# Moving the output add of all but the last batch from VectorE to GpSimd, and splitting the last batch's gating, add and store into four single-tile steps

A Trainium2 kernel in raw Bass, reviewed for correctness before it was run.

## The reference

~~~python
import numpy as np
import jax
import jax.numpy as jnp
def _softmax(x, axis=-1):
    return jax.nn.softmax(x, axis=axis)
def _gelu(x):
    return jax.nn.gelu(x, approximate=True)
def _silu(x):
    return jax.nn.silu(x)
def _sigmoid(x):
    return jax.nn.sigmoid(x)
def _layernorm(x, axis=-1, eps=1e-05):
    m = jnp.mean(x, axis=axis, keepdims=True)
    v = jnp.var(x, axis=axis, keepdims=True)
    return (x - m) / jnp.sqrt(v + eps)
def _scatter_add(tgt, idx, src, axis=0):
    return tgt.at[idx].add(src)
def _segment_sum(src, seg, n):
    return jax.ops.segment_sum(src, seg, n)
kernel_name = 'mk_prb_d1_jaxref_r4_1e4857'
def setup_inputs(seed: int=0):
    np.random.seed(seed)
    _w = jnp.asarray
    def _L0_attn_setup():
        import jax, jax.numpy as jnp
        import numpy as np
        IN_DIM = 256
        OUT_DIM = 256
        key = jax.random.key(seed)
        ks = jax.random.split(key, 7)
        B, S = (4, 512)
        x = jax.random.normal(ks[0], (B, S, IN_DIM), dtype=jnp.float32)
        s = 1.0 / np.sqrt(IN_DIM)
        Wk = jax.random.uniform(ks[1], (OUT_DIM, IN_DIM), minval=-s, maxval=s, dtype=jnp.float32)
        Wq = jax.random.uniform(ks[2], (OUT_DIM, IN_DIM), minval=-s, maxval=s, dtype=jnp.float32)
        Wv = jax.random.uniform(ks[3], (OUT_DIM, IN_DIM), minval=-s, maxval=s, dtype=jnp.float32)
        bk = jax.random.uniform(ks[4], (OUT_DIM,), minval=-s, maxval=s, dtype=jnp.float32)
        bq = jax.random.uniform(ks[5], (OUT_DIM,), minval=-s, maxval=s, dtype=jnp.float32)
        bv = jax.random.uniform(ks[6], (OUT_DIM,), minval=-s, maxval=s, dtype=jnp.float32)
        return {'x': x, 'Wk': Wk, 'bk': bk, 'Wq': Wq, 'bq': bq, 'Wv': Wv, 'bv': bv}
    _L0_attn_in = _L0_attn_setup()
    def _L0_ffn_setup():
        import jax, jax.numpy as jnp
        import numpy as np
        DIM = 256
        def _reference_tuple_inner(x, W_r, W_k, W_v, mu_r, mu_k):
            B, T, C = x.shape
            x_prev = jnp.concatenate([jnp.zeros((B, 1, C), x.dtype), x[:, :-1, :]], axis=1)
            xr = mu_r * x + (1.0 - mu_r) * x_prev
            xk = mu_k * x + (1.0 - mu_k) * x_prev
            r = jax.nn.sigmoid(jnp.einsum('btc,dc->btd', xr, W_r))
            k = jnp.einsum('btc,dc->btd', xk, W_k)
            k_act = jnp.square(jax.nn.relu(k))
            out = r * jnp.einsum('btc,dc->btd', k_act, W_v)
            new_state = x[:, -1, :]
            return (out, new_state)
        key = jax.random.key(seed)
        ks = jax.random.split(key, 6)
        B, T, C = (8, 512, DIM)
        x = jax.random.normal(ks[0], (B, T, C), dtype=jnp.float32)
        s = 1.0 / np.sqrt(C)
        W_r = jax.random.uniform(ks[1], (C, C), jnp.float32, -s, s)
        W_k = jax.random.uniform(ks[2], (C, C), jnp.float32, -s, s)
        W_v = jax.random.uniform(ks[3], (C, C), jnp.float32, -s, s)
        mu_r = jax.random.uniform(ks[4], (C,), jnp.float32)
        mu_k = jax.random.uniform(ks[5], (C,), jnp.float32)
        return {'x': x, 'W_r': W_r, 'W_k': W_k, 'W_v': W_v, 'mu_r': mu_r, 'mu_k': mu_k}
    _L0_ffn_in = _L0_ffn_setup()
    _d = {'L0_attn_x': _L0_attn_in['x'], 'L0_attn_Wk': _L0_attn_in['Wk'], 'L0_attn_bk': _L0_attn_in['bk'], 'L0_attn_Wq': _L0_attn_in['Wq'], 'L0_attn_bq': _L0_attn_in['bq'], 'L0_attn_Wv': _L0_attn_in['Wv'], 'L0_attn_bv': _L0_attn_in['bv'], 'L0_ffn_W_r': _L0_ffn_in['W_r'], 'L0_ffn_W_k': _L0_ffn_in['W_k'], 'L0_ffn_W_v': _L0_ffn_in['W_v'], 'L0_ffn_mu_r': _L0_ffn_in['mu_r'], 'L0_ffn_mu_k': _L0_ffn_in['mu_k']}
    _x0 = _d['L0_attn_x']
    _d['L0_attn_x'] = jax.random.normal(jax.random.fold_in(jax.random.key(seed), 1), (16, 512, 256), dtype=_x0.dtype)
    del _x0
    return _d
def reference(L0_attn_x, L0_attn_Wk, L0_attn_bk, L0_attn_Wq, L0_attn_bq, L0_attn_Wv, L0_attn_bv, L0_ffn_W_r, L0_ffn_W_k, L0_ffn_W_v, L0_ffn_mu_r, L0_ffn_mu_k):
    def _L0_attn_ref(x, Wk, bk, Wq, bq, Wv, bv):
        import jax, jax.numpy as jnp
        import numpy as np
        IN_DIM = 256
        OUT_DIM = 256
        k = jnp.einsum('bsi,oi->bso', x, Wk) + bk
        q = jnp.einsum('bsi,oi->bso', x, Wq) + bq
        v = jnp.einsum('bsi,oi->bso', x, Wv) + bv
        d = k.shape[-1]
        scores = jnp.einsum('bqd,bkd->bqk', q, k) * d ** (-0.5)
        S = x.shape[1]
        causal = jnp.tril(jnp.ones((S, S), dtype=bool))
        scores = jnp.where(causal, scores, -jnp.inf)
        attn = jax.nn.softmax(scores, axis=-1)
        return jnp.einsum('bqk,bkd->bqd', attn, v)
    def _L0_ffn_ref(x, W_r, W_k, W_v, mu_r, mu_k):
        import jax, jax.numpy as jnp
        import numpy as np
        DIM = 256
        def _reference_tuple_inner(x, W_r, W_k, W_v, mu_r, mu_k):
            B, T, C = x.shape
            x_prev = jnp.concatenate([jnp.zeros((B, 1, C), x.dtype), x[:, :-1, :]], axis=1)
            xr = mu_r * x + (1.0 - mu_r) * x_prev
            xk = mu_k * x + (1.0 - mu_k) * x_prev
            r = jax.nn.sigmoid(jnp.einsum('btc,dc->btd', xr, W_r))
            k = jnp.einsum('btc,dc->btd', xk, W_k)
            k_act = jnp.square(jax.nn.relu(k))
            out = r * jnp.einsum('btc,dc->btd', k_act, W_v)
            new_state = x[:, -1, :]
            return (out, new_state)
        return _reference_tuple_inner(x, W_r, W_k, W_v, mu_r, mu_k)[0]
    x = L0_attn_x
    xn = _layernorm(x, axis=-1)
    x = x + _L0_attn_ref(xn, L0_attn_Wk, L0_attn_bk, L0_attn_Wq, L0_attn_bq, L0_attn_Wv, L0_attn_bv) + _L0_ffn_ref(xn, L0_ffn_W_r, L0_ffn_W_k, L0_ffn_W_v, L0_ffn_mu_r, L0_ffn_mu_k)
    return x
_drawn_inputs = setup_inputs
def setup_inputs(seed=0):
    import zlib
    import numpy as np
    out = dict(_drawn_inputs(seed))
    spreads = {}
    factors = {'L0_attn_bk': 64.0, 'L0_attn_bq': 37.212, 'L0_ffn_W_r': 3.182, 'L0_ffn_mu_r': 6.403}
    for name, (base, spread) in spreads.items():
        noise = np.random.default_rng([zlib.crc32(name.encode()), seed]).standard_normal(out[name].shape)
        drawn = base * np.exp(spread * noise) if base else spread * noise
        out[name] = jnp.asarray(drawn.astype(out[name].dtype))
    for name, factor in factors.items():
        out[name] = (out[name] * factor).astype(out[name].dtype)
    return out
~~~

## The kernel before

This version passed the check below.

~~~python
import concourse.bass as bass
from concourse import mybir
from contextlib import ExitStack
def attention_and_channel_mix_kernel(nc, x, Wk, bk, Wq, bq, Wv, bv, Wr, Wkf, Wvf, mu_r, mu_k, out):
    F32 = mybir.dt.float32
    F32R = mybir.dt.float32r
    ALU = mybir.AluOpType
    ACT = mybir.ActivationFunctionType
    AX = mybir.AxisListType
    B, S, D = x.shape
    P = 128
    NT = S // P
    NC = D // P
    EPS = 1e-5
    UNIT = float(D) ** -0.5
    MASKED = -1e30
    PAIR = 2 * D
    WARM_UP = 6
    LOOP = (1, B - 2)
    PROB_AT = {3: 0, 2: 512, 0: 896, 1: 1024}
    PROB_COLS = 1280
    PROB_GROUPS = ((0, 512), (512, 1024), (1024, 1280))
    PROB_TILES = ((3,), (2, 0), (1,))
    SCORES = {3: (0, 0), 2: (1, 0), 1: (2, 0), 0: (2, 256)}
    SCORE_ORDER = (3, 2, 1, 0)
    XT_BANK = (3, 4)
    T_BANK = (5, 4)
    KEY_BANK = (5, 6)
    PROB_BANK = (7, 0, 1)
    GATE_BANK = (2, 3)
    ATTN_BANK = (4, 5)
    FFN_BANK = (6, 7)
    V_BANK = (6, 7)
    ctx = ExitStack()
    with ctx:
        def sb(name, shape, dt=F32):
            return ctx.enter_context(nc.sbuf_tensor(name, shape, dt))
        def sem(name):
            return ctx.enter_context(nc.semaphore(name))
        x_all = sb("x_all", [P, B, NT, D])
        xn = sb("xn", [P, NT, D])
        xT = sb("xT", [P, NC, S + 2])
        x_hi, x_lo = sb("x_hi", [P, NC, S], F32R), sb("x_lo", [P, NC, S], F32R)
        x_first, t_first = sb("x_first", [P, NC, P]), sb("t_first", [P, NC, P])
        diff = sb("diff", [P, NC, S])
        mixk, mixr = sb("mixk", [P, NC, S]), sb("mixr", [P, NC, S])
        mixk_hi, mixk_lo = sb("mixk_hi", [P, NC, S], F32R), sb("mixk_lo", [P, NC, S], F32R)
        mixr_hi, mixr_lo = sb("mixr_hi", [P, NC, S], F32R), sb("mixr_lo", [P, NC, S], F32R)
        t_hi, t_lo = sb("t_hi", [P, NC, S], F32R), sb("t_lo", [P, NC, S], F32R)
        v_hi, v_lo = sb("v_hi", [P, NT, D], F32R), sb("v_lo", [P, NT, D], F32R)
        probs = sb("probs", [P, PROB_COLS])
        pT_hi, pT_lo = sb("pT_hi", [P, PROB_COLS], F32R), sb("pT_lo", [P, PROB_COLS], F32R)
        relu = sb("relu", [P, NC, S])
        act = sb("act", [P, NC, S])
        act_hi, act_lo = sb("act_hi", [P, NC, S], F32R), sb("act_lo", [P, NC, S], F32R)
        gate = sb("gate", [P, NT, D])
        attn = sb("attn", [P, NT, D])
        ffn = sb("ffn", [P, NT, D])
        y = sb("y", [P, NT, D])
        stats = sb("stats", [P, NT, 6])
        mv = sb("mv", [P, NT, 2])
        var_eps, rstd = sb("var_eps", [P, NT]), sb("rstd", [P, NT])
        neg_half = sb("neg_half", [P, NT])
        neg_max, row_sum, inv_sum = sb("neg_max", [P, NT]), sb("row_sum", [P, NT]), sb("inv_sum", [P, NT])
        ident = sb("ident", [P, P])
        mask = sb("mask", [P, 2 * P])
        raw = {n: sb(f"raw_{n}", [P, NC, D]) for n in ("q", "k", "v")}
        raw.update({"r": ffn[:, 0:2, :], "vf": ffn[:, 2:4, :], "kf": y[:, 0:2, :]})
        QKV = {"q": 0, "k": 1, "v": 2}
        bias, shift = sb("bias", [P, 3, NC]), sb("shift", [P, 3, NC])
        row_total, neg_mean_w = sb("row_total", [P, 3, NC]), sb("neg_mean_w", [P, 3, NC])
        mu = {n: sb(f"mu_{n}", [P, NC]) for n in ("r", "k")}
        scratch = {"q": gate[:, 0:2, :], "k": gate[:, 2:4, :], "v": attn[:, 0:2, :]}
        w_hi = {n: sb(f"w_hi_{n}", [P, NC, D], F32R) for n in ("m", "v", "kf", "r", "vf")}
        w_lo = {n: sb(f"w_lo_{n}", [P, NC, D], F32R) for n in ("m", "v", "kf", "r", "vf")}
        psum = ctx.enter_context(nc.psum_tensor("psum", [P, 8, 512], F32))
        def tile_of(banks, i):
            return psum[:, banks[i // 2], (i % 2) * D:(i % 2 + 1) * D]
        def score_tile(i, cols):
            bank, at = SCORES[i]
            return psum[:, bank, at:at + cols]
        def f32(ap):
            return ap.bitcast(F32)
        x_loaded = sem("x_loaded")
        x0_loaded = [sem(f"x0_loaded_{h}") for h in range(2)]
        y_stored = sem("y_stored")
        w_loaded = {n: sem(f"w_loaded_{n}") for n in ("q", "k", "v", "kf", "r", "vf")}
        b_loaded = {n: sem(f"b_loaded_{n}") for n in ("q", "k", "v")}
        mu_loaded = sem("mu_loaded")
        consts_ready, zeroed = sem("consts_ready"), sem("zeroed")
        stats_ready, mv_ready = sem("stats_ready"), sem("mv_ready")
        var_ready, rstd_ready = sem("var_ready"), sem("rstd_ready")
        xn_ready = sem("xn_ready")
        xT_ready = sem("xT_ready")
        xT_copied, x_hi_ready, x_lo_ready = sem("xT_copied"), sem("x_hi_ready"), sem("x_lo_ready")
        diff_ready = sem("diff_ready")
        mixk_ready, mixk_hi_ready, mixk_lo_ready = sem("mixk_ready"), sem("mixk_hi_ready"), sem("mixk_lo_ready")
        mixr_ready, mixr_hi_ready, mixr_lo_ready = sem("mixr_ready"), sem("mixr_hi_ready"), sem("mixr_lo_ready")
        t_ready, t_hi_ready, t_lo_ready = sem("t_ready"), sem("t_hi_ready"), sem("t_lo_ready")
        v_ready, v_hi_ready, v_lo_ready = sem("v_ready"), sem("v_hi_ready"), sem("v_lo_ready")
        masked = sem("masked")
        scores_ready, max_ready, exp_ready = sem("scores_ready"), sem("max_ready"), sem("exp_ready")
        pT_ready, pT_hi_ready, pT_lo_ready = sem("pT_ready"), sem("pT_hi_ready"), sem("pT_lo_ready")
        inv_ready = sem("inv_ready")
        attn_ready, attn_added = sem("attn_ready"), sem("attn_added")
        key_ready, relu_ready = sem("key_ready"), sem("relu_ready")
        act_ready, act_hi_ready, act_lo_ready = sem("act_ready"), sem("act_hi_ready"), sem("act_lo_ready")
        gate_ready, tanh_ready = sem("gate_ready"), sem("tanh_ready")
        ffn_ready, ffn_gated = sem("ffn_ready"), sem("ffn_gated")
        y_ready = sem("y_ready")
        total_ready, mean_ready, shift_ready = sem("total_ready"), sem("mean_ready"), sem("shift_ready")
        w_shifted = {n: sem(f"w_shifted_{n}") for n in ("q", "k", "v")}
        w_ready, w_hi_ready, w_lo_ready = sem("w_ready"), sem("w_hi_ready"), sem("w_lo_ready")
        w_whole_ready, mix_w_lo_ready = sem("w_whole_ready"), sem("mix_w_lo_ready")
        W_BANK = {"kf": 0, "m": 5, "v": 6, "r": 1, "vf": 2}
        W_SCALE = {"m": 1.0, "v": 1.0, "kf": 1.0, "r": 1.0, "vf": 0.5}
        W_AT = {n: i + 1 for i, n in enumerate(W_BANK)}
        LO_AT = {"m": 1, "v": 2}
        MIX_AT = {"kf": 1, "r": 2, "vf": 3}
        block = ctx.enter_context(nc.Block())
        x_v = x.rearrange("b (t p) d -> b p t d", p=P)
        out_v = out.rearrange("b (t p) d -> b p t d", p=P)
        @block.sync
        def _(sp):
            for h in range(2):
                sp.dma_start(x_all[:, 0, 2 * h:2 * h + 2, :], x_v[0, :, 2 * h:2 * h + 2, :]).then_inc(x0_loaded[h], 16)
            def load_w(n, w_in):
                sp.dma_start(raw[n][:, :, :], w_in.rearrange("(o p) c -> p o c", p=P)).then_inc(w_loaded[n], 16)
            load_w("kf", Wkf)
            load_w("v", Wv)
            load_w("r", Wr)
            load_w("vf", Wvf)
            sp.dma_start(x_all[:, 1, :, :], x_v[1]).then_inc(x_loaded, 16)
            def turn(b, load, halves=1):
                if load:
                    sp.wait_ge(x_loaded, 16 * b + 16)
                    sp.dma_start(x_all[:, b + 2, :, :], x_v[b + 2]).then_inc(x_loaded, 16)
                k = NT // halves
                for h in range(halves):
                    sp.wait_ge(y_ready, 2 * b + 2 - (halves - 1 - h))
                    sp.dma_start(out_v[b, :, h * k:(h + 1) * k, :], y[:, h * k:(h + 1) * k, :]).then_inc(y_stored, 16)
            turn(0, load=True)
            with sp.Fori(*LOOP) as b:
                turn(b, load=True)
            turn(B - 2, load=False)
            turn(B - 1, load=False, halves=2)
            sp.wait_ge(y_stored, 16 * (B + 1))
        @block.tensor
        def _(pe):
            def three_passes(dst, parts):
                ops = []
                for (s_hi, s_lo), (m_hi, m_lo) in parts:
                    ops += [(s_hi, m_hi), (s_hi, m_lo), (s_lo, m_hi)]
                for n, (s, m) in enumerate(ops):
                    last = nc.tensor.matmul(dst, s, m, start=(n == 0), stop=(n == len(ops) - 1))
                return last
            def halves(hi, lo, c, cols):
                return hi[:, c, cols], lo[:, c, cols]
            def transpose_x(b, first=False):
                pe.wait_ge(xn_ready, 4 * b + 4)
                if not first:
                    pe.wait_ge(tanh_ready, 2 * b - 2)
                for c in range(NC):
                    for i in range(NT):
                        last = nc.tensor.transpose(psum[:, XT_BANK[c], i * P:(i + 1) * P],
                                                   xn[:, i, c * P:(c + 1) * P], ident[:, :])
                    last.then_inc(xT_ready, 1)
            def project_t(b, first=False):
                pe.wait_ge(x_lo_ready, 2 * b + 2)
                pe.wait_ge(x_hi_ready, 2 * b + 2)
                for d in range(NC):
                    if not first:
                        pe.wait_ge(attn_added, 4 * b - 2 + 2 * d)
                    elif d == 1:
                        pe.wait_ge(xT_copied, NC)
                    three_passes(psum[:, T_BANK[d], :], [
                        (halves(w_hi["m"], w_lo["m"], c, slice(d * P, (d + 1) * P)), halves(x_hi, x_lo, c, slice(0, S)))
                        for c in range(NC)]).then_inc(t_ready, 1)
            def project_v(b, first=False):
                for i in range(NT):
                    if i % 2 == 0 and not first:
                        pe.wait_ge(ffn_gated, 2 * b - 1 + i // 2)
                    last = three_passes(tile_of(V_BANK, i), [
                        (halves(x_hi, x_lo, c, slice(i * P, (i + 1) * P)), halves(w_hi["v"], w_lo["v"], c, slice(0, D)))
                        for c in range(NC)])
                    if i % 2 == 1:
                        last.then_inc(v_ready, 1)
            def transpose_w(n):
                for c in range(NC):
                    for o in range(NC):
                        last = nc.tensor.transpose(psum[:, W_BANK[n], c * D + o * P:c * D + (o + 1) * P],
                                                   raw[n][:, o, c * P:(c + 1) * P], ident[:, :])
                last.then_inc(w_ready, 1)
            pe.wait_ge(zeroed, 1)
            for _ in range(WARM_UP):
                nc.tensor.matmul(psum[:, 7, 0:2 * P], probs[:, 0:P], probs[:, 0:2 * P], start=True, stop=True)
            pe.wait_ge(consts_ready, 4)
            pe.wait_ge(w_loaded["kf"], 16)
            transpose_w("kf")
            pe.wait_ge(w_shifted["q"], 2)
            pe.wait_ge(w_shifted["k"], 2)
            for c in range(NC):
                for o in range(NC):
                    last = nc.tensor.matmul(psum[:, W_BANK["m"], c * D:(c + 1) * D], raw["k"][:, o, c * P:(c + 1) * P],
                                            raw["q"][:, o, :], start=(o == 0), stop=(o == NC - 1))
            last.then_inc(w_ready, 1)
            transpose_x(0, first=True)
            pe.wait_ge(w_shifted["v"], 2)
            transpose_w("v")
            for n in ("r", "vf"):
                pe.wait_ge(w_loaded[n], 16)
                transpose_w(n)
            pe.wait_ge(w_lo_ready, LO_AT["m"])
            project_t(0, first=True)
            pe.wait_ge(w_lo_ready, LO_AT["v"])
            project_v(0, first=True)
            def turn(b, following, first=False):
                pe.wait_ge(t_lo_ready, 2 * b + 2)
                for i in SCORE_ORDER:
                    if first and i > 0:
                        pe.wait_ge(w_whole_ready, 4 - i)
                    if i == 1:
                        pe.wait_ge(tanh_ready, 2 * b)
                    if i > 0:
                        last = three_passes(score_tile(i, (i + 1) * P), [
                            (halves(x_hi, x_lo, c, slice(i * P, (i + 1) * P)), halves(t_hi, t_lo, c, slice(0, (i + 1) * P)))
                            for c in range(NC)])
                    else:
                        for c in range(NC):
                            last = nc.tensor.matmul(score_tile(0, P), x_first[:, c, :], t_first[:, c, :],
                                                    start=(c == 0), stop=(c == NC - 1))
                    if i != 1:
                        last.then_inc(scores_ready, 1)
                if following:
                    transpose_x(b + 1)
                if first:
                    pe.wait_ge(mix_w_lo_ready, MIX_AT["kf"])
                pe.wait_ge(mixk_lo_ready, b + 1)
                pe.wait_ge(v_lo_ready, 2 * b + 1)
                for o in range(NC):
                    three_passes(psum[:, KEY_BANK[o], :], [
                        (halves(w_hi["kf"], w_lo["kf"], c, slice(o * P, (o + 1) * P)), halves(mixk_hi, mixk_lo, c, slice(0, S)))
                        for c in range(NC)]).then_inc(key_ready, 1)
                pe.wait_ge(v_lo_ready, 2 * b + 2)
                for g, tiles in enumerate(PROB_TILES):
                    if g == 0:
                        pe.wait_ge(exp_ready, 4 * b + 1)
                    if g == 1:
                        pe.wait_ge(exp_ready, 4 * b + 4)
                    for i in tiles:
                        for j in range(i + 1):
                            at = PROB_AT[i] + j * P
                            last = nc.tensor.transpose(psum[:, PROB_BANK[g], at % 512:at % 512 + P],
                                                       probs[:, at:at + P], ident[:, :])
                    last.then_inc(pT_ready, 1)
                if first:
                    pe.wait_ge(mix_w_lo_ready, MIX_AT["r"])
                pe.wait_ge(mixr_lo_ready, b + 1)
                for i in range(NT):
                    if following and i == 2:
                        pe.wait_ge(x_hi_ready, 2 * b + 3)
                    last = three_passes(tile_of(GATE_BANK, i), [
                        (halves(mixr_hi, mixr_lo, c, slice(i * P, (i + 1) * P)), halves(w_hi["r"], w_lo["r"], c, slice(0, D)))
                        for c in range(NC)])
                    if i % 2 == 1:
                        last.then_inc(gate_ready, 1)
                if following:
                    pe.wait_ge(x_hi_ready, 2 * b + 4)
                pe.wait_ge(relu_ready, 2 * b + 2)
                for n, i in enumerate((3, 2, 0, 1)):
                    if i > 0:
                        pe.wait_ge(pT_lo_ready, 3 * b + (3, 2, 1)[i - 1])
                    last = three_passes(tile_of(ATTN_BANK, i), [
                        ((pT_hi[:, PROB_AT[i] + j * P:PROB_AT[i] + (j + 1) * P], pT_lo[:, PROB_AT[i] + j * P:PROB_AT[i] + (j + 1) * P]),
                         (v_hi[:, j, :], v_lo[:, j, :])) for j in range(i + 1)])
                    if n % 2 == 1:
                        last.then_inc(attn_ready, 1)
                if first:
                    pe.wait_ge(mix_w_lo_ready, MIX_AT["vf"])
                pe.wait_ge(act_lo_ready, 2 * b + 2)
                for i in range(NT):
                    last = three_passes(tile_of(FFN_BANK, i), [
                        (halves(act_hi, act_lo, c, slice(i * P, (i + 1) * P)), halves(w_hi["vf"], w_lo["vf"], c, slice(0, D)))
                        for c in range(NC)])
                    if i % 2 == 1:
                        last.then_inc(ffn_ready, 1)
                if following:
                    project_t(b + 1)
                    project_v(b + 1)
            turn(0, True, first=True)
            with pe.Fori(*LOOP) as b:
                turn(b, True)
            turn(B - 2, True)
            turn(B - 1, False)
        @block.scalar
        def _(sc):
            for n, w_in in (("q", Wq), ("k", Wk)):
                sc.dma_start(raw[n][:, :, :], w_in.rearrange("(o p) c -> p o c", p=P)).then_inc(w_loaded[n], 16)
            sc.preload_act_table(ACT.Exp)
            for n in ("q", "k", "v"):
                sc.wait_ge(w_loaded[n], 16)
                for o in range(NC):
                    nc.scalar.activation(scratch[n][:, o, :], raw[n][:, o, :], ACT.Copy,
                                         accum_out=row_total[:, QKV[n], o:o + 1]).then_inc(total_ready, 1)
            def whole_x(c):
                nc.scalar.activation(x_first[:, c, :], psum[:, XT_BANK[c], 0:P], ACT.Copy, bias=UNIT)
                nc.scalar.activation(xT[:, c, 1:S + 1], psum[:, XT_BANK[c], :], ACT.Copy).then_inc(xT_copied, 1)
            def upper_x(c):
                nc.scalar.activation(x_hi[:, c, :], psum[:, XT_BANK[c], :], ACT.Copy, bias=UNIT).then_inc(x_hi_ready, 1)
            def copy_x(b):
                sc.wait_ge(mixr_ready, b)
                for c in range(NC):
                    sc.wait_ge(xT_ready, 2 * b + c + 1)
                    whole_x(c)
                    upper_x(c)
            def upper_mix(b, src, dst, src_ready, dst_ready, read):
                sc.wait_ge(src_ready, b + 1)
                sc.wait_ge(read, 2 * b)
                nc.scalar.activation(dst[:, :, :], src[:, :, :], ACT.Copy).then_inc(dst_ready, 1)
            def upper_t(b):
                for d in range(NC):
                    sc.wait_ge(t_ready, 2 * b + d + 1)
                    nc.scalar.activation(t_first[:, d, :], psum[:, T_BANK[d], 0:P], ACT.Copy)
                    nc.scalar.activation(t_hi[:, d, :], psum[:, T_BANK[d], :], ACT.Copy).then_inc(t_hi_ready, 1)
            def upper_v(b):
                for h in range(2):
                    sc.wait_ge(v_ready, 2 * b + h + 1)
                    nc.scalar.activation(v_hi[:, 2 * h:2 * h + 2, :], psum[:, V_BANK[h], :].rearrange("p (t d) -> p t d", d=D),
                                         ACT.Copy).then_inc(v_hi_ready, 1)
            def upper_w(n):
                sc.wait_ge(w_ready, W_AT[n])
                nc.scalar.activation(w_hi[n][:, :, :], psum[:, W_BANK[n], :].rearrange("p (c o) -> p c o", o=D),
                                     ACT.Copy, scale=W_SCALE[n]).then_inc(w_hi_ready, 1)
            def whole_w(n):
                nc.scalar.activation(raw[n][:, :, :], psum[:, W_BANK[n], :].rearrange("p (c o) -> p c o", o=D),
                                     ACT.Copy, scale=W_SCALE[n]).then_inc(w_whole_ready, 1)
            upper_w("kf")
            whole_w("kf")
            upper_w("m")
            for c in range(NC):
                sc.wait_ge(xT_ready, c + 1)
                upper_x(c)
            for c in range(NC):
                sc.wait_ge(x_lo_ready, c + 1)
                whole_x(c)
            upper_w("v")
            upper_t(0)
            upper_w("r")
            whole_w("r")
            upper_w("vf")
            whole_w("vf")
            upper_v(0)
            upper_mix(0, mixk, mixk_hi, mixk_ready, mixk_hi_ready, key_ready)
            upper_mix(0, mixr, mixr_hi, mixr_ready, mixr_hi_ready, gate_ready)
            def turn(b, following):
                for n, i in enumerate(SCORE_ORDER):
                    sc.wait_ge(max_ready, 3 * b + min(n, 2) + 1)
                    nc.scalar.activation(probs[:, PROB_AT[i]:PROB_AT[i] + (i + 1) * P], score_tile(i, (i + 1) * P), ACT.Exp,
                                         bias=neg_max[:, i:i + 1], accum_out=row_sum[:, i:i + 1]).then_inc(exp_ready, 1)
                if following:
                    copy_x(b + 1)
                sc.wait_ge(act_ready, 2 * b)
                for o in range(NC):
                    sc.wait_ge(key_ready, 2 * b + o + 1)
                    nc.scalar.activation(relu[:, o, :], psum[:, KEY_BANK[o], :], ACT.Relu).then_inc(relu_ready, 1)
                for g, (lo, hi) in enumerate(PROB_GROUPS):
                    sc.wait_ge(pT_ready, 3 * b + g + 1)
                    nc.scalar.activation(pT_hi[:, lo:hi], psum[:, PROB_BANK[g], 0:hi - lo], ACT.Copy).then_inc(pT_hi_ready, 1)
                for o in range(NC):
                    sc.wait_ge(act_ready, 2 * b + o + 1)
                    nc.scalar.activation(act_hi[:, o, :], act[:, o, :], ACT.Copy).then_inc(act_hi_ready, 1)
                sc.wait_ge(ffn_gated, 2 * b)
                for h in range(2):
                    sc.wait_ge(gate_ready, 2 * b + h + 1)
                    nc.scalar.activation(gate[:, 2 * h:2 * h + 2, :], psum[:, GATE_BANK[h], :].rearrange("p (t d) -> p t d", d=D),
                                         ACT.Tanh, scale=0.5).then_inc(tanh_ready, 1)
                if following:
                    upper_mix(b + 1, mixk, mixk_hi, mixk_ready, mixk_hi_ready, key_ready)
                    upper_mix(b + 1, mixr, mixr_hi, mixr_ready, mixr_hi_ready, gate_ready)
                    upper_t(b + 1)
                    upper_v(b + 1)
            turn(0, True)
            with sc.Fori(*LOOP) as b:
                turn(b, True)
            turn(B - 2, True)
            turn(B - 1, False)
        @block.vector
        def _(dv):
            def statistics(b, loaded):
                for t in range(NT):
                    loaded(t)
                    nc.vector.bn_stats(stats[:, t, :], x_all[:, b, t, :]).then_inc(stats_ready, 1)
            def aggregate(b):
                for t in range(NT):
                    nc.vector.bn_aggr(mv[:, t, :], stats[:, t, :]).then_inc(mv_ready, 1)
                dv.wait_ge(mv_ready, 4 * b + 4)
                nc.vector.tensor_scalar(var_eps[:, :], mv[:, :, 1], EPS, None, ALU.add).then_inc(var_ready, 1)
            def normalise(b, tiles=range(NT)):
                if 0 in tiles:
                    dv.wait_ge(rstd_ready, b + 1)
                    dv.wait_ge(xT_ready, 2 * b)
                for t in tiles:
                    nc.vector.tensor_scalar(xn[:, t, :], x_all[:, b, t, :], mv[:, t, 0:1], rstd[:, t:t + 1],
                                            ALU.subtract, ALU.mult).then_inc(xn_ready, 1)
            def difference(b):
                dv.wait_ge(xT_copied, 2 * b + 2)
                nc.vector.tensor_tensor(diff[:, :, :], xT[:, :, 1:S + 1], xT[:, :, 0:S], ALU.subtract).then_inc(diff_ready, 1)
            def lower_x(b, whole):
                for c in range(NC):
                    dv.wait_ge(x_hi_ready, 2 * b + c + 1)
                    nc.vector.scalar_tensor_tensor(out=x_lo[:, c, :], in0=whole(c), scalar=UNIT, in1=f32(x_hi[:, c, :]),
                                                   op0=ALU.add, op1=ALU.subtract).then_inc(x_lo_ready, 1)
            def mix(b, m, dst, ready, lo_ready):
                dv.wait_ge(diff_ready, b + 1)
                dv.wait_ge(lo_ready, b)
                for c in range(NC):
                    last = nc.vector.scalar_tensor_tensor(out=dst[:, c, :], in0=diff[:, c, :], scalar=mu[m][:, c:c + 1],
                                                          in1=xT[:, c, 0:S], op0=ALU.mult, op1=ALU.add)
                last.then_inc(ready, 1)
            def lower_t(b, chunks=range(NC)):
                for d in chunks:
                    dv.wait_ge(t_hi_ready, 2 * b + d + 1)
                    nc.vector.tensor_tensor(t_lo[:, d, :], psum[:, T_BANK[d], :], f32(t_hi[:, d, :]),
                                            ALU.subtract).then_inc(t_lo_ready, 1)
            def lower_v(b):
                for h in range(2):
                    dv.wait_ge(v_hi_ready, 2 * b + h + 1)
                    nc.vector.tensor_tensor(v_lo[:, 2 * h:2 * h + 2, :], psum[:, V_BANK[h], :].rearrange("p (t d) -> p t d", d=D),
                                            f32(v_hi[:, 2 * h:2 * h + 2, :]), ALU.subtract).then_inc(v_lo_ready, 1)
            def lower_w(n):
                dv.wait_ge(w_hi_ready, W_AT[n])
                nc.vector.scalar_tensor_tensor(out=w_lo[n][:, :, :], in0=psum[:, W_BANK[n], :].rearrange("p (c o) -> p c o", o=D),
                                               scalar=W_SCALE[n], in1=f32(w_hi[n][:, :, :]), op0=ALU.mult,
                                               op1=ALU.subtract).then_inc(w_lo_ready, 1)
            def prepare(names, at):
                these = slice(QKV[names[0]], QKV[names[-1]] + 1)
                dv.wait_ge(total_ready, NC * (QKV[names[-1]] + 1))
                nc.vector.tensor_scalar(neg_mean_w[:, these, :], row_total[:, these, :], -1.0 / D, None, ALU.mult).then_inc(mean_ready, 1)
                for n in names:
                    dv.wait_ge(b_loaded[n], 16)
                dv.wait_ge(mean_ready, at)
                nc.vector.scalar_tensor_tensor(out=shift[:, these, :], in0=bias[:, these, :], scalar=UNIT,
                                               in1=neg_mean_w[:, these, :], op0=ALU.mult, op1=ALU.add).then_inc(shift_ready, 1)
                dv.wait_ge(shift_ready, at)
                for n in names:
                    for o in range(NC):
                        nc.vector.tensor_scalar(raw[n][:, o, :], raw[n][:, o, :], shift[:, QKV[n], o:o + 1],
                                                UNIT if n == "q" else 1.0, ALU.add, ALU.mult).then_inc(w_shifted[n], 1)
            statistics(0, lambda t: dv.wait_ge(x0_loaded[t // 2], 16))
            dv.wait_ge(stats_ready, 4)
            aggregate(0)
            prepare(("q", "k"), 1)
            normalise(0)
            dv.wait_ge(consts_ready, 4)
            prepare(("v",), 2)
            lower_w("m")
            lower_x(0, lambda c: psum[:, XT_BANK[c], :])
            statistics(1, lambda t: dv.wait_ge(x_loaded, 16))
            lower_w("v")
            dv.wait_ge(stats_ready, 8)
            aggregate(1)
            lower_t(0, (0,))
            dv.wait_ge(mu_loaded, 32)
            mix(0, "k", mixk, mixk_ready, mixk_lo_ready)
            lower_t(0, (1,))
            mix(0, "r", mixr, mixr_ready, mixr_lo_ready)
            normalise(1)
            lower_v(0)
            def turn(b, following, after_next):
                for n, i in enumerate(SCORE_ORDER):
                    if i > 0:
                        dv.wait_ge(scores_ready, 3 * b + n + 1)
                        bank, at = SCORES[i]
                        diagonal = psum[:, bank, at + i * P:at + (i + (1 if i > 1 else 2)) * P]
                        nc.vector.tensor_tensor(diagonal, diagonal, mask[:, 0:P if i > 1 else 2 * P], ALU.add).then_inc(masked, 1)
                        dv.wait_ge(masked, 3 * b + n + 1)
                    last = nc.vector.tensor_reduce(neg_max[:, i:i + 1], score_tile(i, (i + 1) * P), AX.X, ALU.max,
                                                   negate=True)
                    if i != 1:
                        last.then_inc(max_ready, 1)
                if after_next:
                    statistics(b + 2, lambda t: dv.wait_ge(x_loaded, 16 * b + 32) if t == 0 else None)
                    dv.wait_ge(stats_ready, 4 * b + 12)
                dv.wait_ge(exp_ready, 4 * b + 4)
                nc.vector.reciprocal(inv_sum[:, :], row_sum[:, :]).then_inc(inv_ready, 1)
                if after_next:
                    aggregate(b + 2)
                if following:
                    difference(b + 1)
                if after_next:
                    normalise(b + 2, (0, 1))
                for g, (lo, hi) in enumerate(PROB_GROUPS):
                    dv.wait_ge(pT_hi_ready, 3 * b + g + 1)
                    nc.vector.tensor_tensor(pT_lo[:, lo:hi], psum[:, PROB_BANK[g], 0:hi - lo], f32(pT_hi[:, lo:hi]),
                                            ALU.subtract).then_inc(pT_lo_ready, 1)
                if after_next:
                    normalise(b + 2, (2, 3))
                if following:
                    lower_x(b + 1, lambda c: xT[:, c, 1:S + 1])
                if following:
                    mix(b + 1, "k", mixk, mixk_ready, mixk_lo_ready)
                    mix(b + 1, "r", mixr, mixr_ready, mixr_lo_ready)
                dv.wait_ge(inv_ready, b + 1)
                for n, i in enumerate((3, 2, 0, 1)):
                    dv.wait_ge(attn_ready, 2 * b + n // 2 + 1)
                    nc.vector.scalar_tensor_tensor(out=attn[:, i, :], in0=tile_of(ATTN_BANK, i), scalar=inv_sum[:, i:i + 1],
                                                   in1=x_all[:, b, i, :], op0=ALU.mult, op1=ALU.add).then_inc(attn_added, 1)
                dv.wait_ge(tanh_ready, 2 * b + 2)
                dv.wait_ge(attn_added, 4 * b + 4)
                dv.wait_ge(y_stored, 16 * b)
                for h in range(2):
                    two = slice(2 * h, 2 * h + 2)
                    dv.wait_ge(ffn_ready, 2 * b + h + 1)
                    nc.vector.scalar_tensor_tensor(out=ffn[:, two, :], in0=gate[:, two, :], scalar=1.0,
                                                   in1=psum[:, FFN_BANK[h], :].rearrange("p (t d) -> p t d", d=D),
                                                   op0=ALU.add, op1=ALU.mult).then_inc(ffn_gated, 1)
                    dv.wait_ge(ffn_gated, 2 * b + h + 1)
                    nc.vector.tensor_tensor(y[:, two, :], attn[:, two, :], ffn[:, two, :], ALU.add).then_inc(y_ready, 1)
                if following:
                    lower_t(b + 1)
                    lower_v(b + 1)
            turn(0, True, True)
            with dv.Fori(*LOOP) as b:
                turn(b, True, True)
            turn(B - 2, True, False)
            turn(B - 1, False, False)
        @block.gpsimd
        def _(gp):
            def load_bias(n, b_in):
                gp.dma_start(bias[:, QKV[n], :], b_in.rearrange("(o p) -> p o", p=P),
                             allow_slow_non_contiguous=True).then_inc(b_loaded[n], 16)
            gp.memset(probs[:, 0:2 * P], 0.0).then_inc(zeroed, 1)
            gp.memset(neg_half[:, :], -0.5).then_inc(consts_ready, 1)
            gp.memset(xT[:, :, 0:1], 0.0).then_inc(consts_ready, 1)
            load_bias("q", bq)
            load_bias("k", bk)
            load_bias("v", bv)
            for tile in (ident, mask):
                gp.memset(tile[:, :], 0.0).then_inc(zeroed, 1)
            gp.wait_ge(zeroed, 3)
            gp.affine_select(out=ident[:, :], in_=ident[:, :], compare_op=ALU.not_equal, fill=1.0, base=0,
                             pattern=[[-1, P]], channel_multiplier=1).then_inc(consts_ready, 1)
            causal = mask[:, :].rearrange("p (a k) -> p a k", k=P)
            gp.affine_select(out=causal, in_=causal, compare_op=ALU.is_ge, fill=MASKED, base=0,
                             pattern=[[0, 2], [-1, P]], channel_multiplier=1).then_inc(consts_ready, 1)
            def inverse_deviation(b):
                gp.wait_ge(var_ready, b + 1)
                nc.gpsimd.tensor_tensor(rstd[:, :], var_eps[:, :], neg_half[:, :], ALU.pow).then_inc(rstd_ready, 1)
            def lower(b, whole, hi, lo, hi_ready, lo_ready):
                gp.wait_ge(hi_ready, b + 1)
                nc.gpsimd.tensor_tensor(lo[:, :, :], whole[:, :, :], f32(hi[:, :, :]), ALU.subtract).then_inc(lo_ready, 1)
            inverse_deviation(0)
            for n, m_in in (("k", mu_k), ("r", mu_r)):
                gp.dma_start(mu[n][:, :], m_in.rearrange("(c p) -> p c", p=P), allow_slow_non_contiguous=True).then_inc(mu_loaded, 16)
            def lower_w(n):
                gp.wait_ge(w_whole_ready, MIX_AT[n])
                nc.gpsimd.tensor_tensor(w_lo[n][:, :, :], raw[n][:, :, :], f32(w_hi[n][:, :, :]),
                                        ALU.subtract).then_inc(mix_w_lo_ready, 1)
            lower_w("kf")
            gp.wait_ge(xT_copied, 2)
            nc.gpsimd.tensor_tensor(diff[:, :, :], xT[:, :, 1:S + 1], xT[:, :, 0:S], ALU.subtract).then_inc(diff_ready, 1)
            inverse_deviation(1)
            lower_w("r")
            lower(0, mixk, mixk_hi, mixk_lo, mixk_hi_ready, mixk_lo_ready)
            lower_w("vf")
            lower(0, mixr, mixr_hi, mixr_lo, mixr_hi_ready, mixr_lo_ready)
            def turn(b, following, after_next):
                if after_next:
                    inverse_deviation(b + 2)
                for o in range(NC):
                    gp.wait_ge(relu_ready, 2 * b + o + 1)
                    if o == 0:
                        gp.wait_ge(act_hi_ready, 2 * b)
                        gp.wait_ge(act_lo_ready, 2 * b)
                    nc.gpsimd.tensor_tensor(act[:, o, :], relu[:, o, :], relu[:, o, :], ALU.mult).then_inc(act_ready, 1)
                for o in range(NC):
                    gp.wait_ge(act_hi_ready, 2 * b + o + 1)
                    nc.gpsimd.tensor_tensor(act_lo[:, o, :], act[:, o, :], f32(act_hi[:, o, :]),
                                            ALU.subtract).then_inc(act_lo_ready, 1)
                if following:
                    lower(b + 1, mixk, mixk_hi, mixk_lo, mixk_hi_ready, mixk_lo_ready)
                if following:
                    lower(b + 1, mixr, mixr_hi, mixr_lo, mixr_hi_ready, mixr_lo_ready)
            turn(0, True, True)
            with gp.Fori(*LOOP) as b:
                turn(b, True, True)
            turn(B - 2, True, False)
            turn(B - 1, False, False)
_INS = ["L0_attn_x", "L0_attn_Wk", "L0_attn_bk", "L0_attn_Wq", "L0_attn_bq", "L0_attn_Wv", "L0_attn_bv",
        "L0_ffn_W_r", "L0_ffn_W_k", "L0_ffn_W_v", "L0_ffn_mu_r", "L0_ffn_mu_k"]
def kernel(**inputs):
    import numpy as _np
    import concourse.bacc as _bacc
    from concourse import mybir as _mybir
    from concourse.bass_utils import run_bass_kernel_spmd as _run
    nc = _bacc.Bacc("TRN2", target_bir_lowering=False, num_devices=1)
    arrays, args = {}, []
    for name in _INS:
        a = _np.ascontiguousarray(inputs[name])
        arrays[f"in_{name}"] = a
        args.append(nc.dram_tensor(f"in_{name}", a.shape, _mybir.dt.from_np(a.dtype), kind="ExternalInput").ap())
    out = nc.dram_tensor("out_0", inputs["L0_attn_x"].shape, _mybir.dt.float32, kind="ExternalOutput").ap()
    attention_and_channel_mix_kernel(nc, *args, out)
    r = _run(nc, [arrays], core_ids=[0])
    return r.results[0]["out_0"]
~~~

## The change

The change takes the `y = attn + ffn` add off the busy VectorE queue and runs it on GpSimd at the end of each of its turns, except in the last batch. VectorE waits on `y_ready` before it reuses `attn` and `ffn`. For the last batch, the four gating products go to four PSUM banks, so that gate, add and store proceed tile by tile and shorten the tail. The sync engine's load and store steps are separated, and the three-pass matmul helper is rewritten with the same sequence.

~~~diff
--- before.py
+++ after.py
@@ -29,8 +29,9 @@
     PROB_BANK = (7, 0, 1)
     GATE_BANK = (2, 3)
     ATTN_BANK = (4, 5)
     FFN_BANK = (6, 7)
+    LAST_FFN_BANK = (6, 7, 0, 1)
     V_BANK = (6, 7)
     ctx = ExitStack()
     with ctx:
         def sb(name, shape, dt=F32):
@@ -130,30 +131,31 @@
             load_w("v", Wv)
             load_w("r", Wr)
             load_w("vf", Wvf)
             sp.dma_start(x_all[:, 1, :, :], x_v[1]).then_inc(x_loaded, 16)
-            def turn(b, load, halves=1):
-                if load:
-                    sp.wait_ge(x_loaded, 16 * b + 16)
-                    sp.dma_start(x_all[:, b + 2, :, :], x_v[b + 2]).then_inc(x_loaded, 16)
-                k = NT // halves
-                for h in range(halves):
-                    sp.wait_ge(y_ready, 2 * b + 2 - (halves - 1 - h))
-                    sp.dma_start(out_v[b, :, h * k:(h + 1) * k, :], y[:, h * k:(h + 1) * k, :]).then_inc(y_stored, 16)
-            turn(0, load=True)
+            def load_ahead(b):
+                sp.wait_ge(x_loaded, 16 * b + 16)
+                sp.dma_start(x_all[:, b + 2, :, :], x_v[b + 2]).then_inc(x_loaded, 16)
+            def store(b):
+                sp.wait_ge(y_ready, 2 * b + 2)
+                sp.dma_start(out_v[b], y[:, :, :]).then_inc(y_stored, 16)
+            load_ahead(0)
+            store(0)
             with sp.Fori(*LOOP) as b:
-                turn(b, load=True)
-            turn(B - 2, load=False)
-            turn(B - 1, load=False, halves=2)
-            sp.wait_ge(y_stored, 16 * (B + 1))
+                load_ahead(b)
+                store(b)
+            store(B - 2)
+            for t in range(NT):
+                sp.wait_ge(y_ready, 2 * (B - 1) + t + 1)
+                sp.dma_start(out_v[B - 1, :, t, :], y[:, t, :]).then_inc(y_stored, 16)
+            sp.wait_ge(y_stored, 16 * (B - 1 + NT))
         @block.tensor
         def _(pe):
             def three_passes(dst, parts):
-                ops = []
-                for (s_hi, s_lo), (m_hi, m_lo) in parts:
-                    ops += [(s_hi, m_hi), (s_hi, m_lo), (s_lo, m_hi)]
-                for n, (s, m) in enumerate(ops):
-                    last = nc.tensor.matmul(dst, s, m, start=(n == 0), stop=(n == len(ops) - 1))
+                for n, ((s_hi, s_lo), (m_hi, m_lo)) in enumerate(parts):
+                    nc.tensor.matmul(dst, s_hi, m_hi, start=(n == 0), stop=False)
+                    nc.tensor.matmul(dst, s_hi, m_lo, start=False, stop=False)
+                    last = nc.tensor.matmul(dst, s_lo, m_hi, start=False, stop=(n == len(parts) - 1))
                 return last
             def halves(hi, lo, c, cols):
                 return hi[:, c, cols], lo[:, c, cols]
             def transpose_x(b, first=False):
@@ -278,12 +280,12 @@
                 if first:
                     pe.wait_ge(mix_w_lo_ready, MIX_AT["vf"])
                 pe.wait_ge(act_lo_ready, 2 * b + 2)
                 for i in range(NT):
-                    last = three_passes(tile_of(FFN_BANK, i), [
+                    last = three_passes(tile_of(FFN_BANK, i) if following else psum[:, LAST_FFN_BANK[i], 0:D], [
                         (halves(act_hi, act_lo, c, slice(i * P, (i + 1) * P)), halves(w_hi["vf"], w_lo["vf"], c, slice(0, D)))
                         for c in range(NC)])
-                    if i % 2 == 1:
+                    if i % 2 == 1 or not following:
                         last.then_inc(ffn_ready, 1)
                 if following:
                     project_t(b + 1)
                     project_v(b + 1)
@@ -500,23 +502,31 @@
                 if following:
                     mix(b + 1, "k", mixk, mixk_ready, mixk_lo_ready)
                     mix(b + 1, "r", mixr, mixr_ready, mixr_lo_ready)
                 dv.wait_ge(inv_ready, b + 1)
+                dv.wait_ge(y_ready, 2 * b)
                 for n, i in enumerate((3, 2, 0, 1)):
                     dv.wait_ge(attn_ready, 2 * b + n // 2 + 1)
                     nc.vector.scalar_tensor_tensor(out=attn[:, i, :], in0=tile_of(ATTN_BANK, i), scalar=inv_sum[:, i:i + 1],
                                                    in1=x_all[:, b, i, :], op0=ALU.mult, op1=ALU.add).then_inc(attn_added, 1)
                 dv.wait_ge(tanh_ready, 2 * b + 2)
-                dv.wait_ge(attn_added, 4 * b + 4)
-                dv.wait_ge(y_stored, 16 * b)
-                for h in range(2):
-                    two = slice(2 * h, 2 * h + 2)
-                    dv.wait_ge(ffn_ready, 2 * b + h + 1)
-                    nc.vector.scalar_tensor_tensor(out=ffn[:, two, :], in0=gate[:, two, :], scalar=1.0,
-                                                   in1=psum[:, FFN_BANK[h], :].rearrange("p (t d) -> p t d", d=D),
-                                                   op0=ALU.add, op1=ALU.mult).then_inc(ffn_gated, 1)
-                    dv.wait_ge(ffn_gated, 2 * b + h + 1)
-                    nc.vector.tensor_tensor(y[:, two, :], attn[:, two, :], ffn[:, two, :], ALU.add).then_inc(y_ready, 1)
+                if following:
+                    for h in range(2):
+                        two = slice(2 * h, 2 * h + 2)
+                        dv.wait_ge(ffn_ready, 2 * b + h + 1)
+                        nc.vector.scalar_tensor_tensor(out=ffn[:, two, :], in0=gate[:, two, :], scalar=1.0,
+                                                       in1=psum[:, FFN_BANK[h], :].rearrange("p (t d) -> p t d", d=D),
+                                                       op0=ALU.add, op1=ALU.mult).then_inc(ffn_gated, 1)
+                else:
+                    dv.wait_ge(attn_added, 4 * b + 4)
+                    dv.wait_ge(y_stored, 16 * b)
+                    for i in range(NT):
+                        dv.wait_ge(ffn_ready, 2 * b + i + 1)
+                        nc.vector.scalar_tensor_tensor(out=ffn[:, i, :], in0=gate[:, i, :], scalar=1.0,
+                                                       in1=psum[:, LAST_FFN_BANK[i], 0:D],
+                                                       op0=ALU.add, op1=ALU.mult).then_inc(ffn_gated, 1)
+                        dv.wait_ge(ffn_gated, 2 * b + i + 1)
+                        nc.vector.tensor_tensor(y[:, i, :], attn[:, i, :], ffn[:, i, :], ALU.add).then_inc(y_ready, 1)
                 if following:
                     lower_t(b + 1)
                     lower_v(b + 1)
             turn(0, True, True)
@@ -580,8 +590,14 @@
                 if following:
                     lower(b + 1, mixk, mixk_hi, mixk_lo, mixk_hi_ready, mixk_lo_ready)
                 if following:
                     lower(b + 1, mixr, mixr_hi, mixr_lo, mixr_hi_ready, mixr_lo_ready)
+                    gp.wait_ge(attn_added, 4 * b + 4)
+                    gp.wait_ge(y_stored, 16 * b)
+                    for h in range(2):
+                        two = slice(2 * h, 2 * h + 2)
+                        gp.wait_ge(ffn_gated, 2 * b + h + 1)
+                        nc.gpsimd.tensor_tensor(y[:, two, :], attn[:, two, :], ffn[:, two, :], ALU.add).then_inc(y_ready, 1)
             turn(0, True, True)
             with gp.Fori(*LOOP) as b:
                 turn(b, True, True)
             turn(B - 2, True, False)
~~~

## The check

The check is the build for the chip, then a run in the instruction-level simulator with its race detector on. The run must end, and the outputs must be finite and agree with the reference within bounds. The ways it can end:

A. it passes
B. a data race: two accesses to the same memory (SBUF, PSUM or DRAM) that nothing orders, a PSUM bank conflict among them
C. a semaphore race: a wait that different increments can meet, or an increment or clear that is not ordered with a wait and can change what the wait sees
D. deadlock or hang: instructions wait on each other for ever, whether the build finds the cycle, the simulator stops, or the run times out
E. NaN or inf turns up in an output or on the way
F. wrong values: finite, but they differ from the reference by more than the check allows
G. a read of memory that was never written or still holds another tile's data, or an access out of bounds
H. the build refuses the kernel: no space, an operand or instruction that the hardware rules do not allow, or a check of the builder such as low-precision accumulation
I. the chip stops the program with an error

## The review, before the run

**`attn` and `ffn`, now read across engines.** VectorE writes both and GpSimd reads them. Read-after-write is held by `gp.wait_ge(attn_added, 4 * b + 4)` and `gp.wait_ge(ffn_gated, 2 * b + h + 1)`. Reuse is held by `dv.wait_ge(y_ready, 2 * b)`, placed before the first `attn` write of batch b. The `ffn` write follows in the same queue. `y_ready` at 2b means that GpSimd has finished both halves of batch b-1.

**`y`.** GpSimd writes after `gp.wait_ge(y_stored, 16 * b)`, so stores 0..b-1 have landed. The store waits for `2 * b + 2`. In the last batch VectorE writes `y` after seeing `y_ready` at 30 and `y_stored` at 240, which orders it behind GpSimd and store 14.

**Aliases.** `raw["kf"]` is `y[:, 0:2, :]`. Its last reader is GpSimd's `lower_w("kf")`. PE waits for `mix_w_lo_ready` before the key matmuls, and GpSimd waits for `relu_ready` before reaching the add. The `ffn` aliases are covered by PE's wait for `MIX_AT["vf"]` before `ffn_ready`.

**Counts with B = 16.**
- GpSimd adds in turns 0, 1..13 and 14: 15 × 2 = 30 increments of `y_ready`. VectorE adds 31..34, and sync waits for `2 * (B - 1) + t + 1` = 31..34.
- `ffn_ready` reaches 30 before the last batch. PE then increments once per tile, and VectorE waits for 31..34.
- `y_stored` is 15 × 16 + 4 × 16 = 304, equal to `16 * (B - 1 + NT)`. The four last stores overlap, but only the full sum is waited for.

**Two engines increment `y_ready`.** VectorE increments only after its own wait at 30, so all GpSimd increments precede it. Sync's wait for 30 cannot be met by VectorE, because VectorE first needs store 14 complete. In earlier batches GpSimd cannot run ahead, because it needs `attn_added` at 4b+4 and `y_stored` at 16b.

**Deadlock.** The new edge is VectorE turn b waiting for the end of GpSimd turn b-1. That turn needs `mixk_hi`/`mixr_hi` of batch b, whose sources VectorE wrote in turn b-1, plus `attn_added`, `ffn_gated` and an older store. None of these comes from VectorE turn b. `normalise(b + 2)` needs `rstd_ready` from GpSimd turn b, which begins after the add of b-1; that add also needs only VectorE turn b-1. `load_ahead(b)` behind `store(b - 1)` closes no loop either.

**Waits removed from VectorE.** For b < 15 it no longer waits for `attn_added` or `ffn_gated` itself. The `inv_sum` reuse was the doubtful one: `reciprocal` of b+1 overwrites what the `attn` instructions of b read. `lower_t(b + 1)` waits for `t_hi_ready`, hence `t_ready`. PE sends the second `t_ready` only after `attn_added` reaches `4 * (b + 1) - 2 + 2` = 4b+4. The order survives.

**PSUM in the last batch.** `LAST_FFN_BANK = (6, 7, 0, 1)`. Bank 6 held key chunk 1, drained under `relu_ready` at 2b+2. Banks 7, 0 and 1 held the probability transposes. PE waits for `pT_lo_ready` at 3b+1, 3b+2 and 3b+3 in the attention loop, and each lower-part subtraction follows ScalarE's read of the same bank. Nothing writes these banks afterwards. One tile per bank also means that PE fills one while VectorE reads another. The Trainium skill's PSUM page requires this separation by bank and quadrant.

**Matmul helper.** `three_passes` emits the same products in the same order. `start` is on the first product only and `stop` on the last only.

**Shapes and numerics.** `psum[:, bank, 0:D]`, `gate[:, i, :]` and `out_v[B - 1, :, t, :]` are all [128, 256]. GpSimd touches SBUF only, as the skill's PSUM page demands. The add is the same fp32 operation.

**Least trusted place:** the `y_ready` handoff, with two producers and three waiting engines. The values above close it.

Chances: A 92%, B 3%, C 2%, D 1%, E 0.3%, F 0.7%, G 0.3%, H 0.5%, I 0.2%.

Forecast: A

## The result

The version passed the check.

## An earlier try

An earlier version of this change failed with a data race:

~~~text
PsumBankConflict: PSUM bank conflict (core 0): DVE READ(psum) and the earlier PE WRITE(psum) both use PSUM bank 6, partitions 0-31, and nothing orders them: the earlier instruction is PE instruction #2638 and engine DVE is only synchronized with PE instructions through #2632. Two engines may not access one 2048-byte PSUM bank within the same 32-partition quadrant at the same time, reads included and whether or not their bytes overlap (here partitions 0-127 on PE and 0-127 on DVE): the bank is one single-ported RAM per partition and the hardware does not arbitrate. On trn2 the NEFF runs to completion and NRT reports TRAINIUM_NC_ERROR_TYPE_PSUM_COLLISION (NRT_EXEC_COMPLETED_WITH_ERR, code 1004), a colliding read can return corrupted data and a colliding Activation or DVE write is mostly dropped; measured for every pairing of a PE write, an Activation read or write and a DVE read or write in one block, clean across quadrants and across banks. Order the two with a semaphore wait, or put them on different banks. (neuron-cc's scheduler fences such pairs, in a pass concourse does not run; Tile serializes the accesses to each PSUM bank.)
[cut]
~~~

From that version to this one:

~~~diff
--- before.py
+++ after.py
@@ -30,6 +30,7 @@
     GATE_BANK = (2, 3)
     ATTN_BANK = (4, 5)
     FFN_BANK = (6, 7)
+    LAST_FFN_BANK = (6, 7, 0, 1)
     V_BANK = (6, 7)
     ctx = ExitStack()
     with ctx:
@@ -280,7 +281,7 @@
                     pe.wait_ge(mix_w_lo_ready, MIX_AT["vf"])
                 pe.wait_ge(act_lo_ready, 2 * b + 2)
                 for i in range(NT):
-                    last = three_passes(tile_of(FFN_BANK, i), [
+                    last = three_passes(tile_of(FFN_BANK, i) if following else psum[:, LAST_FFN_BANK[i], 0:D], [
                         (halves(act_hi, act_lo, c, slice(i * P, (i + 1) * P)), halves(w_hi["vf"], w_lo["vf"], c, slice(0, D)))
                         for c in range(NC)])
                     if i % 2 == 1 or not following:
@@ -520,7 +521,8 @@
                     dv.wait_ge(y_stored, 16 * b)
                     for i in range(NT):
                         dv.wait_ge(ffn_ready, 2 * b + i + 1)
-                        nc.vector.scalar_tensor_tensor(out=ffn[:, i, :], in0=gate[:, i, :], scalar=1.0, in1=tile_of(FFN_BANK, i),
+                        nc.vector.scalar_tensor_tensor(out=ffn[:, i, :], in0=gate[:, i, :], scalar=1.0,
+                                                       in1=psum[:, LAST_FFN_BANK[i], 0:D],
                                                        op0=ALU.add, op1=ALU.mult).then_inc(ffn_gated, 1)
                         dv.wait_ge(ffn_gated, 2 * b + i + 1)
                         nc.vector.tensor_tensor(y[:, i, :], attn[:, i, :], ffn[:, i, :], ALU.add).then_inc(y_ready, 1)
~~~

## Which parts matter

Each of these was run through the same check:

- the change without its part at lines 134 to 147 (from `def turn(b, load, halves=1):`) of the kernel before: failed with a data race ("RaceCondition: Single-core race (core 0) / WRITE(y) without proper synchronization with prior op READ(y) that updates y_stored to 256, but this WRITE only waited on y_stored >= 240. The prior op is SDMA packets on HWDGE queue of SP (qSPDynamicHW) engines 0,1,2,3,4,5,6,7,8,9,10,11,12,13,14,15 (#36 on engine 0). / Prior Instruction I-101 :  SP DMACopy wait:S[y_ready]>=31 out=[dt.float32@out_0_set+1966080:[[256, 128], [32768, 2], [1, 256]]] in=[dt.float32@y_set:[[1024, 128], [256, 2], [1, 256]]] queue=qSPDynamicHW mode=Copy oob_is_err=True cce_op=AluOpType.")
- the change without its part at lines 151 to 155 (from `ops = []`) of the kernel before: passed the check
- the change without its part at lines 509 to 584 (from `dv.wait_ge(attn_added, 4 * b + 4)`) of the kernel before: deadlocked ("DeadlockException: Deadlock detected! / simulate(): machine quiescent with 5 timeline(s) still parked — deadlock: /   core 0 I-105: parked on SemWait { wait: SyncWait { sync_type: semaphore, id: 157, ant_name: Some("y_ready"), wait_mode: sem_ge_imm, wait_value: Some(33), wait_reg: None }, receive_overhead_ns: 0 }")

## Why

**Last batch, PSUM banks (riskiest).** PE signals `ffn_ready` after each tile, so VectorE reads one tile while PE writes the next. `LAST_FFN_BANK = (6, 7, 0, 1)` gives each tile its own bank.

The earlier try had the same per-tile signals but kept `tile_of(FFN_BANK, i)`, which puts tiles 0 and 1 together in bank 6. It failed there. PE had reached #2638 and VectorE was synchronised only through #2632. The gap of six is one tile, since `three_passes` issues three matmuls for each of two chunks. That try and this version differ only in the bank choice, so the bank choice is the cure.

Banks 7, 0 and 1 are free by then. PE waits for `pT_lo_ready` at 3b+1, 3b+2 and 3b+3 in its attention loop, after their last readers. Bank 6 is released by the wait for `relu_ready` at 2b+2. No run tested leaving those waits out.

**Last batch, stores of `y`.** The first three per-tile adds raise `y_ready` to 31, 32 and 33, and the fourth to 34. Sync waits for `2 * (B - 1) + t + 1` and stores only `y[:, t, :]`.

With the old sync code kept, the first half-store waits for 31 but reads two tiles. VectorE writes tile 1 of `y` only afterwards, holding nothing newer than `y_stored >= 240`. The run reported exactly this race: a DMA waiting for `y_ready` at 31, reading `[256, 2]`, against a write that waited for 240.

**Increment counts.** GpSimd adds two per batch for 15 batches, giving 30. VectorE adds four, giving 34.

With the parts from line 509 to 584 left out, VectorE makes only two increments in every batch, 32 in all, and GpSimd makes none. In code order, sync passes 31 and 32 in its final loop and stands at the third pass, which wants 33. The only producer, VectorE's add in the last turn, has no increment after 32. The run deadlocked with a wait at 33. In this change the store's wait values and the producer count must therefore change together.

**`attn`, `ffn` and `y` across engines.**
- GpSimd reads `attn` and `ffn` after `gp.wait_ge(attn_added, 4 * b + 4)` and `gp.wait_ge(ffn_gated, 2 * b + h + 1)`.
- VectorE overwrites them only after `dv.wait_ge(y_ready, 2 * b)`.
- GpSimd overwrites `y` only after `gp.wait_ge(y_stored, 16 * b)`.

Without the `y_ready` wait, nothing that VectorE waits for before its `attn` writes in the last two batches is signalled after GpSimd's reads of the batch before. In earlier batches `normalise(b + 2)` also waits for `rstd_ready`, which GpSimd raises after the add of b-1, and the `ffn` writes follow `act_lo_ready` through PE's `ffn_ready`. That omission was not run.

**Two producers of `y_ready`.** VectorE passes 30 and `y_stored` at 240 before its first increment. All of GpSimd's increments and store 14 therefore come first.

**Matmul helper.** Leaving out the rewrite of `three_passes` also passed. It issues the same sequence and is not needed for correctness.

**Not settled.** No run isolates the waits GpSimd gained, the wait VectorE gained, or the removal of VectorE's `attn_added` wait in batches that have a successor. They rest on the passing run as a whole and on the reading above.

## On a chip

No run on a chip is shown, so timing is open. The Trainium skill's SBUF page says that a VectorE instruction with two SBUF inputs contends with a GpSimd instruction that reads SBUF, so whether the moved add shortens the kernel is not shown.

## The review in hindsight

The forecast was right. The step that decided the PSUM question was "One tile per bank also means that PE fills one while VectorE reads another", together with the check that banks 6, 7, 0 and 1 had been drained. The earlier try failed in bank 6 precisely because two tiles shared a bank.

The counts "VectorE adds 31..34, and sync waits for `2 * (B - 1) + t + 1` = 31..34" match both other failures. A wait for 31 covering two tiles races, and a producer that stops at 32 leaves the wait for 33 parked.

The review placed least trust in the `y_ready` handoff, though it counts three waiting engines where the code has two, sync and VectorE. Two of the three failures shown involve `y_ready` and one is the bank conflict, so its attention was well placed. Its argument that the order of `inv_sum` reuse survives through `attn_added` and `lower_t` is consistent with the pass, though no run tests it alone.

## What to carry to other kernels

When a signal is made finer, from one per pair of tiles to one per tile, check that the tiles no longer share a PSUM bank, because the consumer now reads while the producer writes the neighbour. Check also that each later step, such as a store, covers only what its wait value stands for. When increments move between engines or change in number, recount the total against the last wait: a producer that stops at 32 hangs a wait for 33.
